# A change to a kernel

A Trainium2 kernel in Tile for eight cores. Each change is traced through the code before it is run; then its result is given, and at the end why.

## The inputs

From the reference program:

~~~python
kernel_name = 'mk_early_fusion_d1_tok_img1024_r4_37cdb2'
~~~

The reference program's inputs, by name, type and shape, before any split over the cores:

~~~text
x: bfloat16 [4, 5, 128, 128]
txt: bfloat16 [4, 512, 256]
L0_tok_W: bfloat16 [320, 256]
L0_tok_gamma: bfloat16 [256]
L0_attn_norm_w: bfloat16 [256]
L0_attn_Wq: bfloat16 [256, 1024]
L0_attn_Wkv: bfloat16 [256, 2048]
L0_attn_Wout: bfloat16 [1024, 256]
L0_attn_Wg: bfloat16 [256, 16]
L0_ffn_gate_w: bfloat16 [256, 8]
L0_ffn_w1: bfloat16 [8, 256, 1024]
L0_ffn_w2: bfloat16 [8, 1024, 256]
~~~

## The kernel

This version passes the check below. Parts that the changes do not touch are left out, as marked.

~~~python
from contextlib import ExitStack
import concourse.bass as bass
import concourse.tile as tile
from concourse import mybir
from concourse.libnrt import PhysicalAddress, logical_to_physical_core_id
from concourse.masks import make_identity
from concourse.replica_groups import get_dma_mask_from_physical
BF = mybir.dt.bfloat16
FH = mybir.dt.float16
F32 = mybir.dt.float32
ACTF = mybir.ActivationFunctionType
ALU = mybir.AluOpType
AX = mybir.AxisListType
PSUM = bass.MemoryType.PSUM
ORDERED = {mybir.EngineType.PE, mybir.EngineType.DVE, mybir.EngineType.Activation}
POOL = mybir.EngineType.Pool
SP = mybir.EngineType.SP
P = 128
NT = 6
NCORES = 8
SLOTS = 192
EPS = 1e-5
RMS_EPS = 1.1920928955078125e-07
CHUNKS = ((0, 2), (2, 4), (4, 6))
SHIFT, SAFE_MIN, SAFE_MAX = 18.0, 1e-30, 1e30
SCORE = 100.0
def input_shard_spec():
    b = ("core_a", "core_b")
    return {
        "x": (b, None, None, None),
        "txt": (b, None, None),
        "L0_attn_Wq": (None, "hbm"),
        "L0_attn_Wout": ("hbm", None),
        "L0_attn_Wg": (None, "hbm"),
        "L0_ffn_w1": ("hbm", None, None),
        "L0_ffn_w2": ("hbm", None, None),
    }
def on_act(e, j):
    return e % 2 == 0 if j >= NT - 2 else True
def rank_of(arm):
    return arm.logical % NCORES
def route(arm, rank):
    logical = arm.logical - arm.logical % NCORES + rank
    phys = logical_to_physical_core_id(logical, arm.node_id_4, trn_type="TRN2")
    pa = PhysicalAddress.from_phys(phys, node_id=arm.node_id_4)
    return pa.pnc, pa.rid, get_dma_mask_from_physical(int(arm) % 128, phys)
def kernel(tc: tile.TileContext, ins: dict, outs: list) -> None:
    with ExitStack() as est:
        Kernel(tc, ins, outs[0], est).run()
class Kernel:
    def __init__(self, tc, ins, out, est):
        self.tc, self.nc, self.ins, self.out, self.est = tc, tc.nc, ins, out, est
        self.cp = est.enter_context(tc.tile_pool(name="const", bufs=1))
        self.wp = est.enter_context(tc.tile_pool(name="work", bufs=3))
        self.groups = [list(range(NCORES))]
    def run(self):
        tc, cp = self.tc, self.cp
        self.recv = cp.tile([P, NT, 256], FH, name="recv")
        self.recv2 = cp.tile([P, NT, 256], FH, name="recv2")
        self.fin = cp.tile([P, 4, NT, 256], BF, name="fin")
        self.flags = cp.tile([P, NCORES, 16], F32, name="flags")
        self.nc.vector.memset(self.recv2[:].rearrange("p j c -> p (j c)").bitcast(F32), 0.0)
        shared = [self.recv[:], self.recv2[:], self.fin[:], self.flags[:]]
        self.true_max = False
        with tc.collective(replica_groups=self.groups, shared_outs=shared, sems=NT + 2 * len(CHUNKS) + 1) as cc:
            self.cc = cc
            self.loads()
# ... lines 68 to 72 left out
    def again(self):
        tc, nc, cp = self.tc, self.nc, self.cp
        self.true_max = True
        self.unlimit = cp.tile([P, 1], F32, name="unlimit")
        nc.vector.reciprocal(out=self.unlimit[:], in_=self.limit[:])
        nc.vector.tensor_scalar(out=self.unlimit[:], in0=self.unlimit[:], scalar1=0.125, scalar2=None, op0=ALU.mult)
        self.headsel = cp.tile([8, 8, P], BF, name="headsel")
        nc.gpsimd.memset(self.headsel[:], 1.0)
        nc.gpsimd.affine_select(
            out=self.headsel[:], in_=self.headsel[:], compare_op=ALU.is_equal, fill=0.0, base=0,
            pattern=[[-1, 8], [0, P]], channel_multiplier=1,
        )
        shared = [self.recv[:], self.recv2[:], self.fin[:]]
        with tc.collective(replica_groups=self.groups, shared_outs=shared, sems=NT + 2 * len(CHUNKS)) as cc:
            self.cc = cc
            self.layer()
    def layer(self):
        tc = self.tc
        with tc.tile_pool(name="ps_a", bufs=4, space=PSUM) as sp, tc.tile_pool(
            name="ps_m", bufs=2, space=PSUM
        ) as mp, tc.tile_pool(name="ps_g", bufs=2, space=PSUM) as gp, tc.tile_pool(name="pt", bufs=22) as ptp:
            self.sp, self.mp, self.gp, self.ptp = sp, mp, gp, ptp
            if not self.true_max:
                self.alloc()
            with tc.manual_schedule(engines=ORDERED):
                self.stages()
        with tc.tile_pool(name="ep", bufs=1, reuse_waits="tile") as ep:
            self.moe(ep)
    def stages(self):
        fast = not self.true_max
        groups = [(i, g) for i in range(NT) for g in range(i + 1)]
        slots = [[] for _ in range(len(groups) + 12)]
        for i in range(NT):
            first, last = i * (i + 1) // 2, i * (i + 1) // 2 + i
            for slot, step, args in (
                (first + (i + 2) // 2, self.values, (i, 0)),
                (last + 1, self.values, (i, 1)),
                (last + 3, self.turn_values, (i,)),
                (last + 4, self.project, (i,)),
                (last + 8, self.residual, (i,)),
                (last + 9, self.turn_residual, (i,)),
                (last + 10, self.gate, (i,)),
                (last + 11, self.keys, (i,)),
                (last + 13, self.turn_keys, (i,)),
                (last + 14, self.keep_keys, (i,)),
            ):
                if slot < len(groups):
                    slots[slot].append((step, args))
        self.blk = [{} for _ in range(NT)]
        self.kept = {}
        if fast:
            self.tokens()
        else:
            self.scores(*groups[0])
            self.scores(*groups[1])
        for n in range(len(groups)):
            if n + 2 < len(groups):
                self.scores(*groups[n + 2])
            for step, args in slots[n]:
                step(*args)
            if fast and n == 4:
                self.late_consts()
        l = NT - 1
        self.values(l, 1)
        self.turn_keys(l - 2)
        self.compare(0)
        self.turn_values(l)
        self.keep_keys(l - 2)
        self.residual(l - 1)
        self.compare(1)
        self.project(l)
        self.turn_residual(l - 1)
        self.count(0)
        self.gate(l - 1)
        self.compare(2)
        self.keys(l - 1)
        self.count(1)
        self.turn_keys(l - 1)
        self.compare(3)
        self.residual(l)
        self.keep_keys(l - 1)
        self.turn_residual(l)
        self.count(2)
        self.gate(l)
        self.count(3)
        self.compare(l - 1)
        self.keys(l)
        self.turn_keys(l)
        self.keep_keys(l)
        self.count(l - 1)
        self.compare(l)
        if fast:
            self.send_check()
        self.count(l)
        for i in range(NT):
            self.normal(i)
    def limiter(self):
        nc, cp, wp = self.nc, self.cp, self.wp
        ps = self.mp.tile([P, 2], F32, name="misc")
        nc.tensor.matmul(ps[:], lhsT=self.onesf[:], rhs=self.squares[:], start=True, stop=True)
        tot = wp.tile([P, 2], F32, name="tot")
        nc.vector.tensor_copy(out=tot[:], in_=ps[:])
        prod = wp.tile([P, 1], F32, name="prod")
        nc.vector.tensor_scalar(
            out=prod[:], in0=tot[:, 0:1], scalar1=tot[:, 1:2], scalar2=1e-30, op0=ALU.mult, op1=ALU.add
        )
        nc.gpsimd.tensor_tensor(out=prod[:], in0=prod[:], in1=self.mhalf[:, 0:1], op=ALU.pow)
        self.limit = cp.tile([P, 1], F32, name="limit")
        nc.vector.tensor_scalar(
            out=self.limit[:], in0=prod[:], scalar1=32.0 * SCORE, scalar2=1.0, op0=ALU.mult, op1=ALU.min
        )
    def send_check(self):
        nc, wp, cc = self.nc, self.wp, self.cc
        l = self.lall[:].rearrange("p i h -> p (i h)")
        ok = wp.tile([P, 2, NT * 8], F32, name="ok")
        nc.vector.tensor_scalar(out=ok[:, 0], in0=l, scalar1=SAFE_MIN, scalar2=None, op0=ALU.is_ge)
        nc.vector.scalar_tensor_tensor(
            out=ok[:, 1], in0=l, scalar=SAFE_MAX, in1=ok[:, 0], op0=ALU.is_le, op1=ALU.mult
        )
        mine = wp.tile([P, 16], F32, name="mine")
        nc.vector.memset(mine[:], 0.0)
        nc.vector.tensor_reduce(out=mine[:, 0:1], in_=ok[:, 1], axis=AX.X, op=ALU.min)
        nc.vector.scalar_tensor_tensor(
            out=mine[:, 0:1], in0=self.limit[:], scalar=1.0, in1=mine[:, 0:1], op0=ALU.is_ge, op1=ALU.mult
        )
        cc.remote_dma_broadcast_einops(
            self.flags[:], mine[:], remote_sem=cc.sems[NT + 2 * len(CHUNKS)], repeat="R p f -> S p R f"
        )
    def read_check(self, pool):
        nc, cp, wp, cc = self.nc, self.cp, self.wp, self.cc
        cc.wait_inc(cc.sems[NT + 2 * len(CHUNKS)], 16, acquire=[self.flags[:]])
        ok = wp.tile([P, 1], BF, name="okall")
        nc.vector.tensor_reduce(out=ok[:], in_=self.flags[:, :, 0], axis=AX.X, op=ALU.min)
        ps = pool.tile([1, 1], F32, name="pg")
        nc.tensor.matmul(ps[:], lhsT=ok[:], rhs=self.ones[:, 0:1], start=True, stop=True)
        self.flag = cp.tile([1, 1], mybir.dt.int32, name="flag")
        nc.vector.tensor_scalar(out=self.flag[:], in0=ps[:], scalar1=P - 0.5, scalar2=None, op0=ALU.is_lt)
    def minus_max(self, i):
        nc, wp, tok, nb = self.nc, self.wp, slice(i * P, (i + 1) * P), i + 1
        neg = wp.tile([P, 8], BF, name="neg")
        for h in range(8):
            m, r = h // 2, slice(64 * (h % 2), 64 * (h % 2) + 64)
            mx = wp.tile([P, 3], F32, name="rowmax")
            nc.vector.memset(mx[:], -3.0e38)
            for c in range(0, i, 4):
                n = min(4, i - c) * P
                ps = self.sp.tile([P, 512], F32, name="sps")
                nc.tensor.matmul(
                    ps[:, 0:n], lhsT=self.qT[r, m, tok], rhs=self.kT[r, m, c * P : c * P + n], start=True, stop=True
                )
                nc.vector.tensor_reduce(out=mx[:, c // 4 : c // 4 + 1], in_=ps[:, 0:n], axis=AX.X, op=ALU.max)
            ps = self.sp.tile([P, P], F32, name="sps")
            nc.tensor.matmul(ps[:], lhsT=self.qT[r, m, tok], rhs=self.kT[r, m, tok], start=True, stop=True)
            own = wp.tile([P, P], F32, name="diag")
            nc.vector.tensor_copy(out=own[:], in_=ps[:])
            nc.gpsimd.affine_select(
                out=own[:], in_=own[:], compare_op=ALU.is_ge, fill=-3.0e38, base=0, pattern=[[-1, P]],
                channel_multiplier=1,
            )
            nc.vector.tensor_reduce(out=mx[:, 2:3], in_=own[:], axis=AX.X, op=ALU.max)
            nc.vector.tensor_reduce(out=neg[:, h : h + 1], in_=mx[:], axis=AX.X, op=ALU.max, negate=True)
        ps = self.mp.tile([8, P], BF, name="misc")
        nc.tensor.transpose(ps[:], neg[:], self.identb[:])
        rows = wp.tile([8, P], BF, name="negT")
        nc.vector.tensor_copy(out=rows[:], in_=ps[:])
        return rows
    def loads(self):
        nc, ins, cp = self.nc, self.ins, self.cp
        x = ins["x"]
        self.x3 = x3 = cp.tile([40, 2048], BF, name="x3")
        def image(c, eng):
            eng.dma_start(
                out=x3[c * 8 : (c + 1) * 8, :].rearrange("p (i w) -> p i w", i=16),
                in_=x[0, c].rearrange("(i p) w -> p i w", p=8),
            )
        self.txt_sb = cp.tile([P, 4, 256], BF, name="txt_sb")
        nc.gpsimd.dma_start(out=self.txt_sb[:], in_=ins["txt"][0].rearrange("(j p) d -> p j d", p=P))
        self.tokw = cp.tile([40, 8, 256], BF, name="tokw")
        nw = cp.tile([P, 2], BF, name="nw")
        self.gamma = cp.tile([P, 256], BF, name="gamma")
        wq = cp.tile([P, 2, 512], BF, name="wq")
        wk = cp.tile([P, 2, 512], BF, name="wk")
        wv = cp.tile([P, 2, 512], BF, name="wv")
        wg = cp.tile([P, 2, 8], BF, name="wg")
# ... lines 257 to 270 left out
        self.warm = cp.tile([P, 1], F32, name="warm0")
        nc.vector.memset(self.warm[:], 0.0)
        self.nw, self.nwf = nw, cp.tile([P, 2], F32, name="nwf")
        self.raw = {"q": wq, "k": wk, "v": wv, "g": wg}
        self.w16 = {n: cp.tile([P, 2, 8 if n == "g" else 512], FH, name="w16" + n) for n in "qkvg"}
        self.squares = cp.tile([P, 2], F32, name="squares")
        self.wo = cp.tile([P, 4, 256], BF, name="wo")
        nc.sync.dma_start(out=self.wo[:], in_=ins["L0_attn_Wout"].rearrange("(k p) d -> p k d", p=P))
        self.gw = cp.tile([P, 2, 8], BF, name="gw")
# ... lines 280 to 282 left out
        self.w1 = cp.tile([P, 4, 2, 1024], BF, name="w1")
        self.w2 = cp.tile([P, 4, 8, 256], BF, name="w2")
# ... lines 285 to 287 left out
    def fold(self, name):
        nc = self.nc
        src, dst = self.raw[name], self.w16[name]
        for k in range(2):
            w = self.nwf[:, k : k + 1]
            if name in "qv":
                nc.scalar.activation(out=dst[:, k], in_=src[:, k], func=ACTF.Copy, scale=w)
            else:
                eng = nc.vector if name == "k" else nc.gpsimd
                eng.tensor_scalar(out=dst[:, k], in0=src[:, k], scalar1=w, scalar2=None, op0=ALU.mult)
    def square(self, name):
        sq, n = self.wp.tile([P, 2, 256], FH, name="sq"), "qk".index(name)
        self.nc.scalar.activation(
            out=sq[:], in_=self.w16[name][:, :, ::2], func=ACTF.Square, accum_out=self.squares[:, n : n + 1]
        )
    def consts(self):
        nc, cp = self.nc, self.cp
        self.mhalf = cp.tile([P, 4], F32, name="mhalf")
        nc.gpsimd.memset(self.mhalf[:], -0.5)
        self.onesf = cp.tile([P, P], F32, name="onesf")
        nc.gpsimd.memset(self.onesf[:], 1.0)
        self.ident = cp.tile([P, P], FH, name="ident")
        make_identity(nc, self.ident[:])
        self.vv = cp.tile([P, NT, 8, 65], FH, name="vv")
        nc.gpsimd.memset(self.vv[:, :, :, 64:65], 2.0)
        self.kk = cp.tile([P, NT, 2, 4, 32], FH, name="kk")
        nc.vector.memset(self.kk[:], 1.0)
        nc.gpsimd.memset(self.kk[:, :, 1, :, 2:4], -1.0)
        self.kT2 = cp.tile([P, 2, NT * P], FH, name="kT2")
        tie = cp.tile([P, 2, 4, 32], BF, name="tie")
        nc.gpsimd.memset(tie[:], 2.0**-16)
        pidx = cp.tile([P, 4], F32, name="pidx")
        nc.gpsimd.iota(pidx[:], [[0, 4]], base=0, channel_multiplier=1, allow_small_or_imprecise_dtypes=True)
        for n, sign in ((0, 1.0), (1, -1.0)):
            nc.gpsimd.tensor_scalar(
                out=tie[:, n, :, n], in0=pidx[:], scalar1=sign * 2.0**-16, scalar2=None, op0=ALU.mult
            )
        self.tie = tie
        self.tieT = cp.tile([P, 2, P], BF, name="tieT")
        self.mean256 = cp.tile([P, P], BF, name="mean256")
        nc.gpsimd.memset(self.mean256[:], 1.0 / 256)
        self.identb = cp.tile([P, P], BF, name="identb")
        make_identity(nc, self.identb[:])
        self.iota = cp.tile([P, SLOTS], BF, name="iota")
        nc.gpsimd.iota(
            self.iota[:], [[1, SLOTS]], base=0, channel_multiplier=0, allow_small_or_imprecise_dtypes=True
        )
        self.alpha = cp.tile([P, 2, 4], F32, name="alpha")
        self.beta = cp.tile([P, NT, 4], F32, name="beta")
        nc.gpsimd.memset(self.alpha[:], 0.5)
        nc.gpsimd.memset(self.alpha[:, 1, 1::2], 1.0)
        for j in range(NT):
            for e0 in range(2):
                later = sum(64 if on_act(e0, k) else 128 for k in range(j + 1, NT))
                nc.gpsimd.memset(self.beta[:, j, e0::2], (64.0 * (j + 1) if on_act(e0, j) else 0.0) - 1.0 + later)
        self.ones = cp.tile([P, 2], BF, name="ones")
        nc.gpsimd.memset(self.ones[:, 0:1], 1.0)
        nc.gpsimd.memset(self.ones[:, 1:2], 0.5)
    def norm_stats(self, srcs, name, bias, scale):
        nc, wp, n = self.nc, self.wp, len(srcs)
        mv = wp.tile([P, n, 2], F32, name=name + "_mv")
        st = wp.tile([P, n, 6], F32, name=name + "_st")
        for k, src in enumerate(srcs):
            nc.vector.bn_stats(out=st[:, k], in_=src)
        for k in range(n):
            nc.vector.bn_aggr(out=mv[:, k], in_=st[:, k])
        ve = wp.tile([P, n], F32, name=name + "_ve")
        nc.vector.tensor_scalar(out=ve[:], in0=mv[:, :, 1], scalar1=scale, scalar2=bias, op0=ALU.mult, op1=ALU.add)
        rs = wp.tile([P, n], F32, name=name + "_rs")
        nc.gpsimd.tensor_tensor(out=rs[:], in0=ve[:], in1=self.mhalf[:, 0:n], op=ALU.pow)
        return [(mv[:, k, 0:1], rs[:, k : k + 1]) for k in range(n)]
    def mean_var(self, src, name, mv=None):
        nc, wp = self.nc, self.wp
        st = wp.tile([P, 6], F32, name=name + "_st")
        nc.vector.bn_stats(out=st[:], in_=src)
        if mv is None:
            mv = wp.tile([P, 2], F32, name=name + "_mv")[:]
        nc.vector.bn_aggr(out=mv, in_=st[:])
        return mv
    def normalize(self, out, src, mean, rstd):
        self.nc.vector.tensor_scalar(
            out=out, in0=src, scalar1=mean, scalar2=rstd, op0=ALU.subtract, op1=ALU.mult
        )
    def transpose2(self, dst, src, pool, name):
        nc = self.nc
        tp = pool.tile([P, 2, P], FH, name=name)
        for k in range(2):
            nc.tensor.transpose(tp[:, k], src[:, k * P : (k + 1) * P], self.ident[:])
        nc.vector.tensor_copy(out=dst, in_=tp[:])
    def tokens(self):
        nc, cp = self.nc, self.cp
        h0i = cp.tile([P, 2, 256], F32, name="h0i")
# ... lines 380 to 382 left out
        for j in range(2):
            hp = self.sp.tile([P, 256], F32, name="sps")
# ... lines 385 to 421 left out
        for j, (mv, st) in enumerate(((mv0, st0), (mv1, st1))):
            nc.gpsimd.tensor_scalar(out=h0i[:, j], in0=mv[1][:], scalar1=st[2], scalar2=None, op0=ALU.mult)
    def late_consts(self):
        nc, cp = self.nc, self.cp
        gps = self.mp.tile([P, 8], F32, name="misc")
        for k in range(2):
            nc.tensor.matmul(gps[:], lhsT=self.mean256[:], rhs=self.gw[:, k], start=k == 0, stop=k == 1)
        self.gwc = cp.tile([P, 2, 8], FH, name="gwc")
        for k in range(2):
            nc.vector.tensor_tensor(out=self.gwc[:, k], in0=self.gw[:, k], in1=gps[:], op=ALU.subtract)
        tp = self.mp.tile([P, 2, P], BF, name="misc")
        for n in range(2):
            nc.tensor.transpose(tp[:, n], self.tie[:, n].rearrange("p e c -> p (e c)"), self.identb[:])
        nc.vector.tensor_copy(out=self.tieT[:], in_=tp[:])
    def image_mean(self, hp):
        nc, wp = self.nc, self.wp
        mv = self.mean_var(hp[:], "tok")
        u = wp.tile([P, 256], F32, name="u")
# ... lines 440 to 442 left out
        ve = wp.tile([P, 2], F32, name="tok_ve")
        nc.vector.tensor_scalar(out=ve[:, 0:1], in0=mv[:, 1:2], scalar1=EPS, scalar2=None, op0=ALU.add)
        t = wp.tile([P, 1], F32, name="tok_t")
# ... lines 446 to 449 left out
    def image_stats(self, t, u, ve):
        nc, wp = self.nc, self.wp
        mu = self.mean_var(u[:], "tokg")
        nc.vector.scalar_tensor_tensor(
            out=ve[:, 1:2], in0=mu[:, 1:2], scalar=1.0 + RMS_EPS, in1=t[:], op0=ALU.mult, op1=ALU.add
        )
        rs = wp.tile([P, 2], F32, name="tok_rs")
        nc.gpsimd.tensor_tensor(out=rs[:], in0=ve[:], in1=self.mhalf[:, 0:2], op=ALU.pow)
        return mu[:, 0:1], rs[:, 1:2], rs[:, 0:1]
    def centred(self, src, mean, rs):
        xn = self.wp.tile([P, 256], FH, name="xn", bufs=4)
        self.normalize(xn[:], src, mean, rs)
        return xn
    def turn(self, j, xn):
        self.transpose2(self.xT[:, :, j * P : (j + 1) * P], xn, self.mp, "misc")
    def alloc(self):
        cp = self.cp
        self.xT = cp.tile([P, 2, NT * P], FH, name="xT")
        self.qT = cp.tile([P, 4, NT * P], FH, name="qT")
        self.kT = cp.tile([P, 4, NT * P], FH, name="kT")
        self.gtanh = cp.tile([P, NT, 8], F32, name="gtanh")
        self.lall = cp.tile([P, NT, 8], F32, name="lall")
        self.own = cp.tile([P, NT, 256], FH, name="own")
        self.hn = cp.tile([P, NT, 256], FH, name="hn")
        self.h1 = cp.tile([P, NT, 256], FH, name="h1")
        self.rank = cp.tile([P, 4, NT], F32, name="rank")
    def qkv(self, i):
        nc, tok = self.nc, slice(i * P, (i + 1) * P)
        for name, dst in (("q", self.qT), ("k", self.kT)):
            ps = self.sp.tile([P, 4, P], F32, name="sps")
# ... lines 480 to 485 left out
            if name == "q":
                nc.scalar.mul(out=dst[:, :, tok], in_=ps[:], mul=self.limit[:])
            else:
                nc.vector.tensor_copy(out=dst[:, :, tok], in_=ps[:])
        ps = self.sp.tile([P, 512], F32, name="sps")
        for k in range(2):
            nc.tensor.matmul(ps[:], lhsT=self.xT[:, k, tok], rhs=self.w16["v"][:, k], start=k == 0, stop=k == 1)
        copy = nc.vector.tensor_copy if i < 2 else nc.scalar.copy
        copy(out=self.vv[:, i, :, 0:64], in_=ps[:].rearrange("p (h d) -> p h d", h=8))
        gp = self.mp.tile([P, 8], F32, name="misc")
        for k in range(2):
            nc.tensor.matmul(gp[:], lhsT=self.xT[:, k, tok], rhs=self.w16["g"][:, k], start=k == 0, stop=k == 1)
        nc.scalar.activation(out=self.gtanh[:, i], in_=gp[:], func=ACTF.Tanh, scale=0.5)
    def scores(self, i, g):
        nc, nb = self.nc, i + 1
        if g == 0:
            self.rows = self.minus_max(i) if self.true_max else None
        rows = self.rows
        shift, scale = (0.0, self.unlimit[:]) if self.true_max else (-SHIFT, 0.125)
        sps = [self.sp.tile([P, 4, P], F32, name="sps") for _ in range(2)]
        diag = []
        for s in range(4):
            m, j = divmod(4 * g + s, nb)
            if j == i:
                diag.append(s)
            for hh in range(2):
                r = slice(64 * hh, 64 * hh + 64)
                nc.tensor.matmul(
                    sps[hh][:, s], lhsT=self.kT[r, m, j * P : (j + 1) * P], rhs=self.qT[r, m, i * P : (i + 1) * P],
                    start=True, stop=rows is None,
                )
                if rows is not None:
                    nc.tensor.matmul(
                        sps[hh][:, s], lhsT=self.headsel[:, 2 * m + hh], rhs=rows[:], start=False, stop=True
                    )
        for hh in range(2):
            pt = self.ptp.tile([P, 4, P], BF, name="pt")
            nc.scalar.activation(out=pt[:], in_=sps[hh][:], func=ACTF.Exp, scale=scale, bias=shift)
            if diag:
                step = diag[1] - diag[0] if len(diag) > 1 else 1
                v = pt[:, diag[0] : diag[-1] + 1 : step]
                nc.gpsimd.affine_select(
                    out=v, in_=v, compare_op=ALU.is_ge, fill=0.0, base=0,
                    pattern=[[0, len(diag)], [1, P]], channel_multiplier=-1,
                )
            for s in range(4):
                m, j = divmod(4 * g + s, nb)
                self.blk[i][2 * m + hh, j] = pt[:, s]
    def values(self, i, half):
        nc, wp, blk, b0 = self.nc, self.wp, self.blk[i], 4 * half
        if half == 0:
            self.kept["osb", i] = wp.tile([P, 8, 64], FH, name="osb")
        osb = self.kept["osb", i]
        ops = self.mp.tile([P, 4, 65], F32, name="misc")
        for hh in range(4):
            for j in range(i + 1):
                nc.tensor.matmul(
                    ops[:, hh], lhsT=blk[b0 + hh, j], rhs=self.vv[:, j, b0 + hh], start=j == 0, stop=j == i
                )
        rl = wp.tile([P, 4], F32, name="rl")
        nc.vector.reciprocal(out=rl[:], in_=ops[:, :, 64])
        nc.vector.tensor_copy(out=self.lall[:, i, b0 : b0 + 4], in_=ops[:, :, 64])
        sc = wp.tile([P, 4], F32, name="sc")
        nc.vector.scalar_tensor_tensor(
            out=sc[:], in0=self.gtanh[:, i, b0 : b0 + 4], scalar=1.0, in1=rl[:], op0=ALU.add, op1=ALU.mult
        )
        nc.vector.tensor_tensor(
            out=osb[:, b0 : b0 + 4], in0=ops[:, :, 0:64], in1=sc[:].unsqueeze(2).broadcast_to([P, 4, 64]),
            op=ALU.mult,
        )
    def turn_values(self, i):
        nc = self.nc
        tps = self.mp.tile([P, 4, P], FH, name="misc")
        of = self.kept.pop(("osb", i))[:].rearrange("p h d -> p (h d)")
        for k in range(4):
            nc.tensor.transpose(tps[:, k], of[:, k * P : (k + 1) * P], self.ident[:])
        oT = self.kept["oT", i] = self.wp.tile([P, 4, P], FH, name="oT")
        nc.vector.tensor_copy(out=oT[:], in_=tps[:])
    def project(self, i):
        nc, cc, oT = self.nc, self.cc, self.kept.pop(("oT", i))
        wps = self.mp.tile([P, 256], F32, name="misc")
        for k in range(4):
            nc.tensor.matmul(wps[:], lhsT=oT[:, k], rhs=self.wo[:, k], start=k == 0, stop=k == 3)
        nc.vector.scalar_tensor_tensor(
            out=self.own[:, i], in0=self.h0[i], scalar=0.5, in1=wps[:], op0=ALU.mult, op1=ALU.add
        )
        for arm in self.tc.SwitchCoreId([POOL]):
            pid, rid, mask = route(arm, rank_of(arm) ^ 1)
            cc.remote_dma(
                self.recv[:, i], self.own[:, i], remote_sem=cc.sems[i], pid=pid, routing_id=rid, dma_engine_mask=mask
            )
    def residual(self, i):
        nc, wp, cc = self.nc, self.wp, self.cc
        cc.wait_inc(cc.sems[i], 16, acquire=[self.recv[:, i]])
        h1 = self.h1[:, i]
        nc.vector.tensor_tensor(out=h1, in0=self.own[:, i], in1=self.recv[:, i], op=ALU.add)
        mv = self.mean_var(h1, "ln2")
        ve = wp.tile([P, 1], F32, name="ln2_ve")
        nc.vector.tensor_scalar(out=ve[:], in0=mv[:, 1:2], scalar1=EPS, scalar2=None, op0=ALU.add)
        rs = wp.tile([P, 1], F32, name="ln2_rs")
        nc.gpsimd.tensor_tensor(out=rs[:], in0=ve[:], in1=self.mhalf[:, 0:1], op=ALU.pow)
        self.kept["ln2", i] = mv[:, 0:1], rs[:]
    def turn_residual(self, i):
        nc = self.nc
        tp = self.gp.tile([P, 2, P], FH, name="post")
        for k in range(2):
            nc.tensor.transpose(tp[:, k], self.h1[:, i, k * P : (k + 1) * P], self.ident[:])
        hT = self.kept["hT", i] = self.wp.tile([P, 2, P], FH, name="hT")
        nc.vector.tensor_copy(out=hT[:], in_=tp[:])
    def gate(self, i):
        nc, wp = self.nc, self.wp
        hT, rs = self.kept.pop(("hT", i)), self.kept["ln2", i][1]
        gp = self.gp.tile([P, 8], F32, name="post")
        for k in range(2):
            nc.tensor.matmul(gp[:], lhsT=hT[:, k], rhs=self.gwc[:, k], start=k == 0, stop=k == 1)
        mx = wp.tile([P, 1], F32, name="mx")
        nc.vector.tensor_reduce(out=mx[:], in_=gp[:], axis=AX.X, op=ALU.max, negate=True)
        nb = wp.tile([P, 1], F32, name="nb")
        nc.vector.tensor_tensor(out=nb[:], in0=mx[:], in1=rs, op=ALU.mult)
        ex = wp.tile([P, 8], F32, name="ex")
        se = wp.tile([P, 1], F32, name="se")
        nc.scalar.activation(out=ex[:], in_=gp[:], func=ACTF.Exp, scale=rs, bias=nb[:], accum_out=se[:])
        self.kept["ex", i] = ex, se
    def keys(self, i):
        nc, wp = self.nc, self.wp
        ex, se = self.kept.pop(("ex", i))
        rse = wp.tile([P, 1], F32, name="rse")
        nc.vector.reciprocal(out=rse[:], in_=se[:])
        flat = self.kk[:, i].rearrange("p n e c -> p (n e c)")
        hi, lo = (flat[:, c : c + 252].rearrange("p (n r) -> p n r", n=2)[:, :, 0:97:32] for c in (2, 3))
        full = wp.tile([P, 4], F32, name="full")
        for dst, src in ((hi, ex[:, 0:4].unsqueeze(1).broadcast_to([P, 2, 4])), (full[:], ex[:, 0:4])):
            nc.vector.tensor_scalar(
                out=dst, in0=src, scalar1=rse[:], scalar2=2.0**14, op0=ALU.mult, op1=ALU.mult
            )
        nc.vector.tensor_tensor(
            out=lo, in0=full[:].unsqueeze(1).broadcast_to([P, 2, 4]), in1=hi, op=ALU.subtract
        )
    def turn_keys(self, i):
        nc = self.nc
        tp = self.kept["keys", i] = self.gp.tile([P, 2, P], FH, name="post")
        for n in range(2):
            nc.tensor.transpose(tp[:, n], self.kk[:, i, n].rearrange("p e c -> p (e c)"), self.ident[:])
    def keep_keys(self, i):
        self.nc.vector.tensor_copy(
            out=self.kT2[:, :, i * P : (i + 1) * P], in_=self.kept.pop(("keys", i))[:]
        )
    def normal(self, i):
        mean, rs = self.kept.pop(("ln2", i))
        self.nc.gpsimd.tensor_scalar(
            out=self.hn[:, i], in0=self.h1[:, i], scalar1=mean, scalar2=rs, op0=ALU.subtract, op1=ALU.mult
        )
    def compare(self, j):
        nc, wp, n = self.nc, self.wp, (j + 1) * P
        pieces = [(c0, min(n, c0 + 512)) for c0 in range(0, n, 512)]
        racc = wp.tile([P, len(pieces), 4], F32, name=f"racc{len(pieces)}")
        G = [wp.tile([P, NT * P], BF, name="G", bufs=8) for _ in range(4)]
        self.kept["G", j] = racc, G
        for x, (c0, c1) in enumerate(pieces):
            for e in range(4):
                rows, trow = slice(32 * e, 32 * e + 4), slice(32 * e, 32 * e + 2)
                w, last = c1 - c0, c1 == n
                dps = self.sp.tile([P, 512], F32, name="sps")
                nc.tensor.matmul(
                    dps[:, 0:w], lhsT=self.kT2[rows, 0, j * P : (j + 1) * P], rhs=self.kT2[rows, 1, c0:c1],
                    start=True, stop=not last, tile_position=(32 * e, 0),
                )
                if last:
                    nc.tensor.matmul(
                        dps[:, w - P : w], lhsT=self.tieT[trow, 0], rhs=self.tieT[trow, 1], start=False, stop=True,
                        tile_position=(32 * e, 0),
                    )
                acc = racc[:, x, e : e + 1]
                if on_act(e, j):
                    nc.scalar.activation(
                        out=G[e][:, c0:c1], in_=dps[:, 0:w], func=ACTF.Sign, bias=2.0**-60, accum_out=acc
                    )
                else:
                    nc.vector.tensor_scalar(
                        out=G[e][:, c0:c1], in0=dps[:, 0:w], scalar1=0.0, scalar2=0.0, op0=ALU.is_ge, op1=ALU.add,
                        accum_out=acc,
                    )
    def count(self, j):
        nc, wp = self.nc, self.wp
        racc, G = self.kept.pop(("G", j))
        if j:
            cs = self.mp.tile([P, 4, NT], F32, name="misc")
            for e in range(4):
                k = 1 if on_act(e, j) else 0
                for i in range(j):
                    nc.tensor.matmul(
                        cs[:, e, i : i + 1], lhsT=G[e][:, i * P : (i + 1) * P], rhs=self.ones[:, k : k + 1],
                        start=True, stop=True,
                    )
        if j == NT - 1:
            warm = wp.tile([P, 4], F32, name="warm")
            nc.scalar.activation(out=warm[:], in_=racc[:, 1], func=ACTF.Gelu)
        row = racc[:, 0]
        if racc.shape[1] == 2:
            nc.vector.tensor_tensor(out=row, in0=row, in1=racc[:, 1], op=ALU.add)
        t2 = wp.tile([P, 4], F32, name="t2")
        nc.vector.tensor_tensor(out=t2[:], in0=row, in1=self.alpha[:, j // (NT - 2)], op=ALU.mult)
        nc.vector.tensor_tensor(out=self.rank[:, :, j], in0=t2[:], in1=self.beta[:, j], op=ALU.add)
        if j:
            r = self.rank[:, :, 0:j]
            nc.vector.tensor_tensor(out=r, in0=r, in1=cs[:, :, 0:j], op=ALU.subtract)
    def moe(self, ep):
        nc, tc, rank = self.nc, self.tc, self.rank
        oh = ep.tile([P, NT, 4, SLOTS], FH, name="oh")
        xin = ep.tile([P, 4, 2, SLOTS], FH, name="xin")
        hT = ep.tile([P, 4, 8, SLOTS], FH, name="hTe")
        ohT = ep.tile([P, 6, NT * P], FH, name="ohT")
        y = ep.tile([P, 6, 256], FH, name="y")
        psl = ep.tile([P, 6], F32, name="psl")
        facc = ep.tile([P, NT, 256], F32, name="facc")
        part = ep.tile([P, NT, 256], FH, name="part")
        res = ep.tile([P, NT, 256], BF, name="res")
        for e in range(4):
            for j in range(NT):
                nc.vector.tensor_scalar(
                    out=oh[:, j, e], in0=self.iota[:], scalar1=rank[:, e, j : j + 1], scalar2=None,
                    op0=ALU.is_equal,
                )
        with tc.tile_pool(name="ps_e", bufs=2, space=PSUM) as pp:
            for q in range(2):
                pair = a, b = (2 * q, 2 * q + 1)
                parts = [[(a, 0, 0, P)], [(a, P, 0, 64), (b, 0, 64, 64)], [(b, 64, 0, P)]]
                for e in pair:
                    ps = pp.tile([P, 2, SLOTS], F32, name="pg")
                    for cb in range(2):
                        for j in range(NT):
                            nc.tensor.matmul(
                                ps[:, cb], lhsT=self.hn[:, j, cb * P : (cb + 1) * P], rhs=oh[:, j, e],
                                start=j == 0, stop=j == NT - 1,
                            )
                    nc.vector.tensor_copy(out=xin[:, e], in_=ps[:])
                for e in pair:
                    for m in range(0, 8, 2):
                        ps = pp.tile([P, 2, SLOTS], F32, name="pu")
# ... lines 725 to 731 left out
                for c, segs in enumerate(parts):
                    c += 3 * q
                    tp = pp.tile([P, NT * P], FH, name="pt2", bufs=1)
# ... lines 735 to 738 left out
                    pps = pp.tile([P, 1], F32, name="pg")
# ... lines 740 to 745 left out
                    nc.vector.tensor_scalar(
                        out=psl[:, c : c + 1], in0=pps[:], scalar1=2.0**-14, scalar2=None, op0=ALU.mult
                    )
                for c, segs in enumerate(parts):
                    c += 3 * q
                    ps = pp.tile([P, 256], F32, name="py", bufs=1)
# ... lines 752 to 760 left out
                for j in range(NT):
                    ps = pp.tile([P, 256], F32, name="po")
# ... lines 763 to 779 left out
    def swap_halves(self, part, c):
        cc, js = self.cc, slice(*CHUNKS[c])
        for arm in self.tc.SwitchCoreId([POOL]):
            r = rank_of(arm)
            pid, rid, mask = route(arm, r ^ 1)
            theirs = slice(64, 128) if r % 2 == 0 else slice(0, 64)
            cc.remote_dma(
                self.recv2[theirs, js], part[theirs, js], remote_sem=cc.sems[NT + c], pid=pid, routing_id=rid,
                dma_engine_mask=mask,
            )
# ... lines 790 to 810 left out
~~~

## The check

Each version is built for the chip and then run in the instruction-level simulator with its race detector on. The run must end, and the outputs must be finite and agree with the reference within bounds. A version can fail by a data race, a semaphore race, a deadlock, NaN or inf, wrong values, a read of memory that it has not written, or a refusal by the build. The simulator fills memory that was never written with NaN and refuses most reads of bytes that still belong to an earlier tile. Tile gives a tile its slot at its first write; tiles of one tag take their slots in the order in which the code first writes them, while other ready work may be reordered; a deadlock over slots is found when the kernel is built.

## Change 1, to the kernel above

~~~diff
--- before.py
+++ after.py
@@ -36,7 +36,15 @@
         "L0_ffn_w2": ("hbm", None, None),
     }
 def on_act(e, j):
-    return e % 2 == 0 if j >= NT - 2 else True
+    return j < NT - 2 or (e != 3 if j == NT - 2 else e % 2 == 0)
+def in_turn(*steps):
+    steps = list(steps)
+    while steps:
+        for step in list(steps):
+            try:
+                next(step)
+            except StopIteration:
+                steps.remove(step)
 def rank_of(arm):
     return arm.logical % NCORES
 def route(arm, rank):
@@ -116,7 +124,7 @@
                 (last + 13, self.turn_keys, (i,)),
                 (last + 14, self.keep_keys, (i,)),
             ):
-                if slot < len(groups):
+                if slot < len(groups) - 1:
                     slots[slot].append((step, args))
         self.blk = [{} for _ in range(NT)]
         self.kept = {}
@@ -128,44 +136,31 @@
         for n in range(len(groups)):
             if n + 2 < len(groups):
                 self.scores(*groups[n + 2])
-            for step, args in slots[n]:
-                step(*args)
+            in_turn(*(step(*args) for step, args in slots[n]))
             if fast and n == 4:
                 self.late_consts()
         l = NT - 1
-        self.values(l, 1)
-        self.turn_keys(l - 2)
-        self.compare(0)
-        self.turn_values(l)
-        self.keep_keys(l - 2)
-        self.residual(l - 1)
-        self.compare(1)
-        self.project(l)
-        self.turn_residual(l - 1)
-        self.count(0)
-        self.gate(l - 1)
-        self.compare(2)
-        self.keys(l - 1)
-        self.count(1)
-        self.turn_keys(l - 1)
-        self.compare(3)
-        self.residual(l)
-        self.keep_keys(l - 1)
-        self.turn_residual(l)
-        self.count(2)
-        self.gate(l)
-        self.count(3)
-        self.compare(l - 1)
-        self.keys(l)
-        self.turn_keys(l)
-        self.keep_keys(l)
-        self.count(l - 1)
-        self.compare(l)
+        cmp = [self.compare(j) for j in range(NT)]
+        in_turn(self.values(l, 1), self.keys(l - 2))
+        in_turn(self.turn_keys(l - 2), cmp[0])
+        in_turn(self.turn_values(l), self.keep_keys(l - 2), self.residual(l - 1))
+        in_turn(self.project(l), self.turn_residual(l - 1), cmp[1])
+        in_turn(self.gate(l - 1), self.count(0))
+        in_turn(cmp[2], self.keys(l - 1))
+        in_turn(self.turn_keys(l - 1), self.count(1))
+        in_turn(self.keep_keys(l - 1), cmp[3])
+        in_turn(self.residual(l), self.count(2))
+        in_turn(self.turn_residual(l), *(self.normal(i) for i in range(l - 1)))
+        next(cmp[4])
+        in_turn(self.gate(l), self.count(3))
+        next(cmp[4])
+        in_turn(self.keys(l))
+        in_turn(self.turn_keys(l), cmp[4])
+        in_turn(self.keep_keys(l))
+        in_turn(cmp[5], self.count(l - 1), self.normal(l - 1))
         if fast:
             self.send_check()
-        self.count(l)
-        for i in range(NT):
-            self.normal(i)
+        in_turn(self.count(l), self.normal(l))
     def limiter(self):
         nc, cp, wp = self.nc, self.cp, self.wp
         ps = self.mp.tile([P, 2], F32, name="misc")
@@ -185,9 +180,9 @@
         nc, wp, cc = self.nc, self.wp, self.cc
         l = self.lall[:].rearrange("p i h -> p (i h)")
         ok = wp.tile([P, 2, NT * 8], F32, name="ok")
-        nc.vector.tensor_scalar(out=ok[:, 0], in0=l, scalar1=SAFE_MIN, scalar2=None, op0=ALU.is_ge)
+        nc.vector.tensor_scalar(out=ok[:, 0], in0=l, scalar1=1.0 / SAFE_MAX, scalar2=None, op0=ALU.is_ge)
         nc.vector.scalar_tensor_tensor(
-            out=ok[:, 1], in0=l, scalar=SAFE_MAX, in1=ok[:, 0], op0=ALU.is_le, op1=ALU.mult
+            out=ok[:, 1], in0=l, scalar=1.0 / SAFE_MIN, in1=ok[:, 0], op0=ALU.is_le, op1=ALU.mult
         )
         mine = wp.tile([P, 16], F32, name="mine")
         nc.vector.memset(mine[:], 0.0)
@@ -332,14 +327,26 @@
         nc.gpsimd.iota(
             self.iota[:], [[1, SLOTS]], base=0, channel_multiplier=0, allow_small_or_imprecise_dtypes=True
         )
-        self.alpha = cp.tile([P, 2, 4], F32, name="alpha")
+        self.alpha = cp.tile([P, NT, 4], F32, name="alpha")
         self.beta = cp.tile([P, NT, 4], F32, name="beta")
         nc.gpsimd.memset(self.alpha[:], 0.5)
-        nc.gpsimd.memset(self.alpha[:, 1, 1::2], 1.0)
         for j in range(NT):
-            for e0 in range(2):
-                later = sum(64 if on_act(e0, k) else 128 for k in range(j + 1, NT))
-                nc.gpsimd.memset(self.beta[:, j, e0::2], (64.0 * (j + 1) if on_act(e0, j) else 0.0) - 1.0 + later)
+            rows = [
+                (64.0 * (j + 1) if on_act(e, j) else 0.0) - 1.0
+                + sum(64 if on_act(e, k) else 128 for k in range(j + 1, NT))
+                for e in range(4)
+            ]
+            for e in range(4):
+                if not on_act(e, j):
+                    nc.gpsimd.memset(self.alpha[:, j, e : e + 1], 1.0)
+            for v in sorted(set(rows)):
+                where = [e for e in range(4) if rows[e] == v]
+                step = where[1] - where[0] if len(where) > 1 else 1
+                if where == list(range(where[0], where[-1] + 1, step)):
+                    nc.gpsimd.memset(self.beta[:, j, where[0] : where[-1] + 1 : step], v)
+                else:
+                    for e in where:
+                        nc.gpsimd.memset(self.beta[:, j, e : e + 1], v)
         self.ones = cp.tile([P, 2], BF, name="ones")
         nc.gpsimd.memset(self.ones[:, 0:1], 1.0)
         nc.gpsimd.memset(self.ones[:, 1:2], 0.5)
@@ -542,13 +549,15 @@
                 nc.tensor.matmul(
                     ops[:, hh], lhsT=blk[b0 + hh, j], rhs=self.vv[:, j, b0 + hh], start=j == 0, stop=j == i
                 )
-        rl = wp.tile([P, 4], F32, name="rl")
-        nc.vector.reciprocal(out=rl[:], in_=ops[:, :, 64])
-        nc.vector.tensor_copy(out=self.lall[:, i, b0 : b0 + 4], in_=ops[:, :, 64])
+        yield
+        rl = self.lall[:, i, b0 : b0 + 4]
+        nc.vector.reciprocal(out=rl, in_=ops[:, :, 64])
+        yield
         sc = wp.tile([P, 4], F32, name="sc")
         nc.vector.scalar_tensor_tensor(
-            out=sc[:], in0=self.gtanh[:, i, b0 : b0 + 4], scalar=1.0, in1=rl[:], op0=ALU.add, op1=ALU.mult
-        )
+            out=sc[:], in0=self.gtanh[:, i, b0 : b0 + 4], scalar=1.0, in1=rl, op0=ALU.add, op1=ALU.mult
+        )
+        yield
         nc.vector.tensor_tensor(
             out=osb[:, b0 : b0 + 4], in0=ops[:, :, 0:64], in1=sc[:].unsqueeze(2).broadcast_to([P, 4, 64]),
             op=ALU.mult,
@@ -559,6 +568,7 @@
         of = self.kept.pop(("osb", i))[:].rearrange("p h d -> p (h d)")
         for k in range(4):
             nc.tensor.transpose(tps[:, k], of[:, k * P : (k + 1) * P], self.ident[:])
+        yield
         oT = self.kept["oT", i] = self.wp.tile([P, 4, P], FH, name="oT")
         nc.vector.tensor_copy(out=oT[:], in_=tps[:])
     def project(self, i):
@@ -566,6 +576,7 @@
         wps = self.mp.tile([P, 256], F32, name="misc")
         for k in range(4):
             nc.tensor.matmul(wps[:], lhsT=oT[:, k], rhs=self.wo[:, k], start=k == 0, stop=k == 3)
+        yield
         nc.vector.scalar_tensor_tensor(
             out=self.own[:, i], in0=self.h0[i], scalar=0.5, in1=wps[:], op0=ALU.mult, op1=ALU.add
         )
@@ -579,7 +590,13 @@
         cc.wait_inc(cc.sems[i], 16, acquire=[self.recv[:, i]])
         h1 = self.h1[:, i]
         nc.vector.tensor_tensor(out=h1, in0=self.own[:, i], in1=self.recv[:, i], op=ALU.add)
-        mv = self.mean_var(h1, "ln2")
+        yield
+        st = wp.tile([P, 6], F32, name="ln2_st")
+        nc.vector.bn_stats(out=st[:], in_=h1)
+        yield
+        mv = wp.tile([P, 2], F32, name="ln2_mv")
+        nc.vector.bn_aggr(out=mv[:], in_=st[:])
+        yield
         ve = wp.tile([P, 1], F32, name="ln2_ve")
         nc.vector.tensor_scalar(out=ve[:], in0=mv[:, 1:2], scalar1=EPS, scalar2=None, op0=ALU.add)
         rs = wp.tile([P, 1], F32, name="ln2_rs")
@@ -590,6 +607,7 @@
         tp = self.gp.tile([P, 2, P], FH, name="post")
         for k in range(2):
             nc.tensor.transpose(tp[:, k], self.h1[:, i, k * P : (k + 1) * P], self.ident[:])
+        yield
         hT = self.kept["hT", i] = self.wp.tile([P, 2, P], FH, name="hT")
         nc.vector.tensor_copy(out=hT[:], in_=tp[:])
     def gate(self, i):
@@ -598,8 +616,10 @@
         gp = self.gp.tile([P, 8], F32, name="post")
         for k in range(2):
             nc.tensor.matmul(gp[:], lhsT=hT[:, k], rhs=self.gwc[:, k], start=k == 0, stop=k == 1)
+        yield
         mx = wp.tile([P, 1], F32, name="mx")
         nc.vector.tensor_reduce(out=mx[:], in_=gp[:], axis=AX.X, op=ALU.max, negate=True)
+        yield
         nb = wp.tile([P, 1], F32, name="nb")
         nc.vector.tensor_tensor(out=nb[:], in0=mx[:], in1=rs, op=ALU.mult)
         ex = wp.tile([P, 8], F32, name="ex")
@@ -611,6 +631,7 @@
         ex, se = self.kept.pop(("ex", i))
         rse = wp.tile([P, 1], F32, name="rse")
         nc.vector.reciprocal(out=rse[:], in_=se[:])
+        yield
         flat = self.kk[:, i].rearrange("p n e c -> p (n e c)")
         hi, lo = (flat[:, c : c + 252].rearrange("p (n r) -> p n r", n=2)[:, :, 0:97:32] for c in (2, 3))
         full = wp.tile([P, 4], F32, name="full")
@@ -618,6 +639,7 @@
             nc.vector.tensor_scalar(
                 out=dst, in0=src, scalar1=rse[:], scalar2=2.0**14, op0=ALU.mult, op1=ALU.mult
             )
+        yield
         nc.vector.tensor_tensor(
             out=lo, in0=full[:].unsqueeze(1).broadcast_to([P, 2, 4]), in1=hi, op=ALU.subtract
         )
@@ -626,23 +648,24 @@
         tp = self.kept["keys", i] = self.gp.tile([P, 2, P], FH, name="post")
         for n in range(2):
             nc.tensor.transpose(tp[:, n], self.kk[:, i, n].rearrange("p e c -> p (e c)"), self.ident[:])
+        yield
     def keep_keys(self, i):
         self.nc.vector.tensor_copy(
             out=self.kT2[:, :, i * P : (i + 1) * P], in_=self.kept.pop(("keys", i))[:]
         )
+        yield
     def normal(self, i):
         mean, rs = self.kept.pop(("ln2", i))
-        self.nc.gpsimd.tensor_scalar(
-            out=self.hn[:, i], in0=self.h1[:, i], scalar1=mean, scalar2=rs, op0=ALU.subtract, op1=ALU.mult
-        )
+        self.normalize(self.hn[:, i], self.h1[:, i], mean, rs)
+        yield
     def compare(self, j):
         nc, wp, n = self.nc, self.wp, (j + 1) * P
         pieces = [(c0, min(n, c0 + 512)) for c0 in range(0, n, 512)]
         racc = wp.tile([P, len(pieces), 4], F32, name=f"racc{len(pieces)}")
         G = [wp.tile([P, NT * P], BF, name="G", bufs=8) for _ in range(4)]
         self.kept["G", j] = racc, G
-        for x, (c0, c1) in enumerate(pieces):
-            for e in range(4):
+        for e in range(4):
+            for x, (c0, c1) in enumerate(pieces):
                 rows, trow = slice(32 * e, 32 * e + 4), slice(32 * e, 32 * e + 2)
                 w, last = c1 - c0, c1 == n
                 dps = self.sp.tile([P, 512], F32, name="sps")
@@ -665,6 +688,7 @@
                         out=G[e][:, c0:c1], in0=dps[:, 0:w], scalar1=0.0, scalar2=0.0, op0=ALU.is_ge, op1=ALU.add,
                         accum_out=acc,
                     )
+            yield
     def count(self, j):
         nc, wp = self.nc, self.wp
         racc, G = self.kept.pop(("G", j))
@@ -680,12 +704,15 @@
         if j == NT - 1:
             warm = wp.tile([P, 4], F32, name="warm")
             nc.scalar.activation(out=warm[:], in_=racc[:, 1], func=ACTF.Gelu)
+        yield
         row = racc[:, 0]
         if racc.shape[1] == 2:
             nc.vector.tensor_tensor(out=row, in0=row, in1=racc[:, 1], op=ALU.add)
         t2 = wp.tile([P, 4], F32, name="t2")
-        nc.vector.tensor_tensor(out=t2[:], in0=row, in1=self.alpha[:, j // (NT - 2)], op=ALU.mult)
+        nc.vector.tensor_tensor(out=t2[:], in0=row, in1=self.alpha[:, j], op=ALU.mult)
+        yield
         nc.vector.tensor_tensor(out=self.rank[:, :, j], in0=t2[:], in1=self.beta[:, j], op=ALU.add)
+        yield
         if j:
             r = self.rank[:, :, 0:j]
             nc.vector.tensor_tensor(out=r, in0=r, in1=cs[:, :, 0:j], op=ALU.subtract)
~~~

### Trace

1. The hunks, in order.
 - `on_act`: for j=4 only e=3 goes to DVE; j=5 is unchanged. New `in_turn` steps generators round robin.
 - `stages`: slot bound `len(groups) - 1`; slots run through `in_turn`; the tail is rewritten and `normal` moves into it.
 - `send_check`: the bounds become reciprocals of the old ones.
 - `consts`: `alpha` grows to [P, 6, 4]; `beta` is filled per e.
 - `values`: `rl` becomes a slice of `lall`.
 - `values`, `turn_values`, `project`, `residual`, `turn_residual`, `gate`, `keys`, `turn_keys`, `keep_keys`, `compare`, `count`: yields added. PSUM tags are `misc` (2), `post` (2) and `sps` (4).
 - `residual`: `mean_var` is inlined, with tags `ln2_st` and `ln2_mv`.
 - `normal`: from `nc.gpsimd.tensor_scalar` to `self.normalize`, which issues `self.nc.vector.tensor_scalar`.
 - `compare`: loop order is e outside, pieces inside.

2. Slot bound. There are 21 groups, and `last` is 0, 2, 5, 9, 14, 20 for i=0..5. The steps at slot 20: `keys(3)` at 9+11=20. Others near it are `keep_keys(2)` at 19, `residual(4)` at 22 and `values(5,1)` at 21. Only `keys(3)` is dropped, and the tail has `in_turn(self.values(l, 1), self.keys(l - 2))`. Nothing is lost.

3. Are all callables handed to `in_turn` generators? All nine methods in the `slots` tuple contain `yield`; so do `compare`, `count` and `normal`. `send_check` has none and is called directly. `cmp[4]` is advanced twice by `next`, then finished by `in_turn(self.turn_keys(l), cmp[4])`; its four yields allow that.

4. Do interleaved `misc` users overrun two buffers while DVE is held in order? `values` holds `ops` from round 1 to round 4.
 - Slot 1: `values(0,0)`, `values(0,1)`: two.
 - Slot 8: `residual(0)`, `turn_values(2)`, `values(3,0)`: two.
 - Slot 13: `turn_keys(0)`, `keys(1)`, `residual(2)`, `project(3)`, `values(4,0)`: two.
 - Slot 18: `turn_keys(2)`, `turn_residual(3)`, `project(4)`, `values(5,0)`: two.
No slot has a third, so that suspicion does not lead to a cycle.

5. `post` has two buffers, and `turn_keys` holds one until `keep_keys`. Slot 15: `turn_keys(1)` and `gate(2)`. Slot 18: `turn_keys(2)` and `turn_residual(3)`. Slot 19: `keep_keys(2)` frees one, then `gate(3)`. In the tail, `turn_keys(4)` then `keep_keys(4)` come before `turn_residual(5)`. At most two are live.

6. `G`, eight buffers. `cmp[0]` and `cmp[1]` fill eight; `count(0)` precedes `cmp[2]`, `count(1)` precedes `cmp[3]`, `count(2)` precedes the first `next(cmp[4])`, `count(3)` precedes `cmp[5]`. Each compare finds four returned buffers. `cmp[5]` beside `count(4)` reuses the G of j=3, already counted. This closes.

7. Values. At j=4: e=0,2 give 320-1+64=383, e=1 gives 319+128=447, e=3 gives -1+128=127; `where` for 383 is [0, 2] with step 2, equal to its range. At j=5, [0, 2] and [1, 3] likewise. `count` takes `k` from the same `on_act`, and `alpha[:, j]` is 1.0 exactly where `on_act` is false. The check now tests 1/l between 1e-30 and 1e30, the same interval for l. `reciprocal` writes fp32 SBUF from a single PSUM input, which the Trainium skill's PSUM page allows (at most one PSUM tensor input on VectorE). Reading `rl` back is a tracked dependency in Tile.

8. Now the move of `normal`. The new line is `self.normalize(self.hn[:, i], self.h1[:, i], mean, rs)`, with `mean, rs = self.kept.pop(("ln2", i))`. `mean` is `mv[:, 0:1]` of a tile made by `mv = wp.tile([P, 2], F32, name="ln2_mv")`; `rs` is tag `ln2_rs`. Both come from `self.wp = est.enter_context(tc.tile_pool(name="work", bufs=3))` and neither overrides `bufs`. So three slots exist per tag, and each tile stays in use until its `normal`.

9. Who writes these tags, and when? `residual(0)` at slot 8, `residual(1)` at 10, `residual(2)` at 13, `residual(3)` at 17, `residual(4)` and `residual(5)` in the tail. The first three writes fill all three `ln2_mv` slots. The fourth is `nc.vector.bn_aggr(out=mv[:], in_=st[:])` in `residual(3)`, on DVE at slot 17.

10. When is the tile of i=0 released? After its last reader, `normal(0)`. Its only call is `in_turn(self.turn_residual(l), *(self.normal(i) for i in range(l - 1)))` in the tail, after all slots. It is now a VectorE instruction. `ORDERED` is `{PE, DVE, Activation}`, and `stages` runs under `tc.manual_schedule(engines=ORDERED)`, so DVE keeps the order of the code: the `bn_aggr` of `residual(3)` stands before `normal(0)`.

11. Could the old arrangement have met the same shortage, and if so why did it end? Its `normal` calls came even later, after `count(l)`, with the same three buffers. But they were `nc.gpsimd.tensor_scalar`, and Pool is absent from `ORDERED`. `normal(0)` needs only `h1`, `mean` and `rs` of i=0, all ready after slot 8, so the scheduler could place it on Pool before `residual(3)` needed the slot. That freedom is what the change removes.

12. The cycle, written out: `bn_aggr` of `residual(3)` needs an `ln2_mv` slot; a slot needs `normal(0)`, `normal(1)` or `normal(2)`; each of those is behind that `bn_aggr` in the DVE order. The `ln2_rs` tag has the same shape: the Pool `pow` of `residual(3)` waits for a `normal` on DVE, and that `normal` sits behind DVE work. No other reader or release breaks it: `gate(i)` reads `rs` but is not the last reader, and the last reader of `mv` is `normal(i)`.

13. Remaining places. `project` keeps `SwitchCoreId([POOL])` whole after its yield, so no block is left open across a yield. `residual` still waits on `cc.sems[i]` once per i, before any yield; no semaphore count changes. `compare` writes distinct `racc` columns under either loop order. Whether the left-out parts of `moe` and `run` matter does not affect the finding.

14. Forecast. The ring over `ln2_mv` is met on every schedule that honours DVE order, already while the kernel is scheduled at build time. No data or semaphore fault was found before it. A deadlock is expected; the remaining doubt is whether `manual_schedule` holds DVE strictly to code order.

Verdict before the run: it deadlocks (chance of passing: 7 in 100).

### Result

The version deadlocked.

~~~text
concourse.bass_interp.DeadlockException: Deadlock detected!
Tile ln2_mv_3248 (needed by I-3249, InstBNStatsAggregate from kernel.py::598) is waiting for a slot of tag 'ln2_mv' (without tag= or offset=, a tile's tag is its name) of pool 'work' (bufs=3); all of that tag's slots are held by ln2_mv_1880, ln2_mv_2477, ln2_mv_3115.
If the tiles on a line above must be live at the same time, raise bufs= for their tag or give some of them another tag.
Core 0, ins I-3251, InstTensorScalarPtr from kernel.py::601 deadlocked waiting for instruction I-3249, InstBNStatsAggregate from kernel.py::598 to complete in instruction I-3251
Core 0, ins I-3253, InstTensorTensor from kernel.py::603 deadlocked waiting for instruction I-3251, InstTensorScalarPtr from kernel.py::601 to complete in instruction I-3253
Core 0, ins I-3308, InstTensorCopy from kernel.py::612 deadlocked waiting for instruction I-3251, InstTensorScalarPtr from kernel.py::601 to start in instruction I-3308
Core 0, ins I-3309, InstTensorScalarPtr from kernel.py::580 deadlocked waiting for instruction I-3308, InstTensorCopy from kernel.py::612 to start in instruction I-3309
Core 0, ins I-3310, BassTileSwitchBlock from kernel.py::583 deadlocked waiting for instruction I-3309, InstTensorScalarPtr from kernel.py::580 to complete in instruction I-3310
Core 0, ins I-3823, InstReciprocal from kernel.py::554 deadlocked waiting for instruction I-3309, InstTensorScalarPtr from kernel.py::580 to start in instruction I-3823
Core 0, ins I-3825, InstTensorScalarPtr from kernel.py::557 deadlocked waiting for instruction I-3823, InstReciprocal from kernel.py::554 to complete in instruction I-3825
Core 0, ins I-3826, InstTensorTensor from kernel.py::561 deadlocked waiting for instruction I-3825, InstTensorScalarPtr from kernel.py::557 to complete in instruction I-3826
Core 0, ins I-3826, InstTensorTensor from kernel.py::561 deadlocked waiting for instruction I-3823, InstReciprocal from kernel.py::554 to start in instruction I-3826
[cut]
~~~

## Trying a fix

Steps 8 to 12 found this: `ln2_mv_3248`, needed by I-3249 at line 598, is the tile of `residual(3)`; the three holders await `normal` calls later on DVE. All six residuals precede `normal(0)`, so `ln2_mv` needs NT slots; `ln2_rs` is given NT slots likewise.

~~~diff
--- before.py
+++ after.py
@@ -595,10 +595,10 @@
         nc.vector.bn_stats(out=st[:], in_=h1)
         yield
-        mv = wp.tile([P, 2], F32, name="ln2_mv")
+        mv = wp.tile([P, 2], F32, name="ln2_mv", bufs=NT)
         nc.vector.bn_aggr(out=mv[:], in_=st[:])
         yield
         ve = wp.tile([P, 1], F32, name="ln2_ve")
         nc.vector.tensor_scalar(out=ve[:], in0=mv[:, 1:2], scalar1=EPS, scalar2=None, op0=ALU.add)
-        rs = wp.tile([P, 1], F32, name="ln2_rs")
+        rs = wp.tile([P, 1], F32, name="ln2_rs", bufs=NT)
         nc.gpsimd.tensor_tensor(out=rs[:], in0=ve[:], in1=self.mhalf[:, 0:1], op=ALU.pow)
         self.kept["ln2", i] = mv[:, 0:1], rs[:]
~~~

Six slots hold the statistics of all six residuals, so no write waits for a later `normal`; both tags are covered. Padded to 32 bytes, six extra slots cost about 192 bytes per partition. Recounting gives at most two live `misc` and two live `post` tiles, and eight `G` slots suffice. A second pass finds every slot released by `normal`. A hidden fault in the interleaving or in left-out lines remains the main risk. Chance of passing: 88 in 100.

The patched version passed the check.

The run confirms that six slots for `ln2_mv` and `ln2_rs` let the build finish, and that no second fault shows; the patched version was not run on a chip. The patch cures the shortage and keeps `normal` on VectorE, giving up only about 192 bytes per partition. The `ln2_rs` hunk was never tested alone. Issuing `normal(0)` ahead of `residual(3)`, and each later one in time, could also mend it.

## Why change 1 failed

A tag's slot returns only after the last use of its tile, and an engine held in code order cannot run that use ahead of a write that waits for the slot when the write stands earlier in the order. The text under the check says when a tile takes its slot, and the message names the three tiles that hold all of them; the order comes from `ORDERED` and the message. Before the change the same three buffers likely sufficed because `normal` ran on Pool, which is free to run it before the fourth `residual`.

On a chip. The build stops while the instructions are being ordered, so no program exists and nothing reaches a chip.

The trace in hindsight. The forecast was right, and steps 8 to 12 decided it. Step 11, that Pool's freedom saved the old arrangement, is an inference: no printed schedule shows where `normal(0)` landed. Step 12 leaves the `ln2_rs` ring vague. It would close through `gate(3)`, whose `nb` reads `rs` on DVE ahead of `normal(0)`; that ring alone was not run, and the patched version widens both tags. The failing result settles step 14's doubt whether DVE is held to code order.

To carry over. When a late consumer moves from an engine the scheduler may reorder to one held in code order, take each first write of a tag it reads and count that tile together with the earlier tiles of the tag whose last use stands later in that order. If the count exceeds `bufs` and the order puts those last uses behind the write, or behind an instruction that waits for the write, the build deadlocks.
